# A change to a kernel

A Trainium2 kernel in Tile for eight cores. Each change is traced through the code before it is run; then its result is given, and at the end why.

## The reference

~~~python
import numpy as np
import jax
import jax.numpy as jnp
def _softmax(x, axis=-1):
    return jax.nn.softmax(x, axis=axis)
def _gelu(x):
    return jax.nn.gelu(x, approximate=True)
def _silu(x):
    return jax.nn.silu(x)
def _sigmoid(x):
    return jax.nn.sigmoid(x)
def _layernorm(x, axis=-1, eps=1e-05):
    m = jnp.mean(x, axis=axis, keepdims=True)
    v = jnp.var(x, axis=axis, keepdims=True)
    return (x - m) / jnp.sqrt(v + eps)
def _scatter_add(tgt, idx, src, axis=0):
    return tgt.at[idx].add(src)
def _segment_sum(src, seg, n):
    return jax.ops.segment_sum(src, seg, n)
kernel_name = 'mk_flamingo_gated_d1_seqx_r4_27bb30'
def setup_float32(seed: int=0):
    np.random.seed(seed)
    _w = jnp.asarray
    def _rec_inputs():
        import jax
        import jax.numpy as jnp
        _rk = jax.random.key(0)
        x = 7.22e-05 + 1 * jax.random.normal(jax.random.fold_in(_rk, 1), (16, 256, 256), jnp.float32)
        _lenS = 256 - jax.random.randint(jax.random.fold_in(_rk, 7), (16,), 0, max(1, 256 // 4) + 1, jnp.int32)
        _lenS2 = 256 - jax.random.randint(jax.random.fold_in(_rk, 8), (16,), 0, max(1, 256 // 4) + 1, jnp.int32)
        _ctx_1024P = jax.random.normal(jax.random.fold_in(_rk, 11), (16, 16, 256), jnp.float32)
        _ctx_1024c = jax.random.dirichlet(jax.random.fold_in(_rk, 511), 0.3 * jnp.ones((16,), jnp.float32), (16, 256))
        _ctx_1024t = jnp.einsum('bsk,bkd->bsd', _ctx_1024c, _ctx_1024P)
        _ctx_1024t = _ctx_1024t * jax.lax.rsqrt(jnp.mean(jnp.square(_ctx_1024t)) + 1e-12) * 0.953939
        ctx_1024 = 4.13588e-05 + 0.999923 * (_ctx_1024t + 0.3 * jax.random.normal(jax.random.fold_in(_rk, 611), (16, 256, 256), jnp.float32))
        _g = jax.random.normal(jax.random.fold_in(_rk, 9001), (2, 1), jnp.float32)
        _g = jnp.sign(_g) * jnp.maximum(jnp.abs(_g), 1.0) + (_g == 0) * 1.0
        g_xattn = _g[0]
        g_ffn = _g[1]
        return (x, ctx_1024, g_xattn, g_ffn)
    x, ctx_1024, g_xattn, g_ffn = _rec_inputs()
    def _L0_xattn_setup():
        import jax, jax.numpy as jnp
        import numpy as np
        import math
        BSZ, SEQ, DIM, NHEADS = (4, 512, 256, 16)
        HEAD_DIM = DIM // NHEADS
        key = jax.random.key(0)
        ks = jax.random.split(key, 7)
        s = 1.0 / math.sqrt(DIM)
        return {'q': jax.random.normal(ks[0], (BSZ, SEQ, DIM), jnp.float32), 'k': jax.random.normal(ks[1], (BSZ, SEQ, DIM), jnp.float32), 'v': jax.random.normal(ks[2], (BSZ, SEQ, DIM), jnp.float32), 'wq': jax.random.normal(ks[3], (DIM, DIM), jnp.float32) * s, 'wk': jax.random.normal(ks[4], (DIM, DIM), jnp.float32) * s, 'wv': jax.random.normal(ks[5], (DIM, DIM), jnp.float32) * s, 'wo': jax.random.normal(ks[6], (DIM, DIM), jnp.float32) * s}
    _L0_xattn_all = _L0_xattn_setup()
    _L0_xattn_in = {k: v for k, v in _L0_xattn_all.items() if k in ('wq', 'wk', 'wv', 'wo')}
    del _L0_xattn_all
    def _L0_ffn_setup():
        import jax, jax.numpy as jnp
        import numpy as np
        B, S, D_MODEL, D_FF, E, R, TOP_K = (4, 512, 256, 1024, 8, 16, 2)
        key = jax.random.key(0)
        ks = jax.random.split(key, 9)
        sd = 1.0 / np.sqrt(D_MODEL)
        return {'hidden_states': jax.random.normal(ks[0], (B, S, D_MODEL), jnp.float32), 'wi': jax.random.normal(ks[1], (D_FF, D_MODEL), jnp.float32) * sd, 'bi': jax.random.normal(ks[2], (D_FF,), jnp.float32) * 0.01, 'wo': jax.random.normal(ks[3], (D_MODEL, D_FF), jnp.float32) * (1.0 / np.sqrt(D_FF)), 'bo': jax.random.normal(ks[4], (D_MODEL,), jnp.float32) * 0.01, 'lora_A': jax.random.normal(ks[5], (E, R, D_MODEL), jnp.float32) * sd, 'lora_B': jax.random.normal(ks[6], (E, D_FF, R), jnp.float32) * 0.02, 'gate_w': jax.random.normal(ks[7], (E, D_MODEL), jnp.float32) * sd, 'gate_b': jax.random.normal(ks[8], (E,), jnp.float32) * 0.01}
    _L0_ffn_all = _L0_ffn_setup()
    _L0_ffn_in = {k: v for k, v in _L0_ffn_all.items() if k in ('wi', 'bi', 'wo', 'bo', 'lora_A', 'lora_B', 'gate_w', 'gate_b')}
    del _L0_ffn_all
    return {'x': x, 'ctx_1024': ctx_1024, 'g_xattn': g_xattn, 'g_ffn': g_ffn, 'L0_xattn_wq': _L0_xattn_in['wq'], 'L0_xattn_wk': _L0_xattn_in['wk'], 'L0_xattn_wv': _L0_xattn_in['wv'], 'L0_xattn_wo': _L0_xattn_in['wo'], 'L0_ffn_wi': _L0_ffn_in['wi'], 'L0_ffn_bi': _L0_ffn_in['bi'], 'L0_ffn_wo': _L0_ffn_in['wo'], 'L0_ffn_bo': _L0_ffn_in['bo'], 'L0_ffn_lora_A': _L0_ffn_in['lora_A'], 'L0_ffn_lora_B': _L0_ffn_in['lora_B'], 'L0_ffn_gate_w': _L0_ffn_in['gate_w'], 'L0_ffn_gate_b': _L0_ffn_in['gate_b']}
def reference_float32(x, ctx_1024, g_xattn, g_ffn, L0_xattn_wq, L0_xattn_wk, L0_xattn_wv, L0_xattn_wo, L0_ffn_wi, L0_ffn_bi, L0_ffn_wo, L0_ffn_bo, L0_ffn_lora_A, L0_ffn_lora_B, L0_ffn_gate_w, L0_ffn_gate_b):
    import jax
    import jax.numpy as jnp
    def _L0_xattn_ref(q, k, v, wq, wk, wv, wo):
        import jax, jax.numpy as jnp
        import numpy as np
        import math
        BSZ, SEQ, DIM, NHEADS = (4, 512, 256, 16)
        HEAD_DIM = DIM // NHEADS
        bsz, seqlen, _ = q.shape
        xq = (q @ wq.T).reshape(bsz, seqlen, NHEADS, HEAD_DIM).transpose(0, 2, 1, 3)
        xk = (k @ wk.T).reshape(bsz, seqlen, NHEADS, HEAD_DIM).transpose(0, 2, 1, 3)
        xv = (v @ wv.T).reshape(bsz, seqlen, NHEADS, HEAD_DIM).transpose(0, 2, 1, 3)
        scores = jnp.einsum('bhqd,bhkd->bhqk', xq, xk) / math.sqrt(HEAD_DIM)
        causal = jnp.tril(jnp.ones((seqlen, seqlen), dtype=bool))
        scores = jnp.where(causal[None, None], scores, -jnp.inf)
        attn = jax.nn.softmax(scores.astype(jnp.float32), axis=-1).astype(xq.dtype)
        out = jnp.einsum('bhqk,bhkd->bhqd', attn, xv)
        out = out.transpose(0, 2, 1, 3).reshape(bsz, seqlen, NHEADS * HEAD_DIM)
        return out @ wo.T
    def _L0_ffn_ref(hidden_states, wi, bi, wo, bo, lora_A, lora_B, gate_w, gate_b):
        import jax, jax.numpy as jnp
        import numpy as np
        B, S, D_MODEL, D_FF, E, R, TOP_K = (4, 512, 256, 1024, 8, 16, 2)
        logits = jnp.einsum('bsd,ed->bse', hidden_states, gate_w) + gate_b
        scores = jax.nn.softmax(logits, axis=-1)
        top_v, top_i = jax.lax.top_k(scores, TOP_K)
        val_sum = top_v.sum(axis=-1)
        out = jnp.zeros_like(hidden_states)
        for e in range(E):
            count = (top_i == e).sum(axis=-1).astype(hidden_states.dtype)
            gate = count * val_sum
            inter = jnp.einsum('bsd,fd->bsf', hidden_states, wi) + bi + jnp.einsum('bsr,fr->bsf', jnp.einsum('bsd,rd->bsr', hidden_states, lora_A[e]), lora_B[e])
            h = jax.nn.relu(inter)
            expert_out = jnp.einsum('bsf,df->bsd', h, wo) + bo
            out = out + gate[..., None] * expert_out
        return out
    x = x + jnp.tanh(g_xattn[0]) * _L0_xattn_ref(_layernorm(x, axis=-1), ctx_1024, ctx_1024, L0_xattn_wq, L0_xattn_wk, L0_xattn_wv, L0_xattn_wo)
    x = x + jnp.tanh(g_ffn[0]) * _L0_ffn_ref(_layernorm(x, axis=-1), L0_ffn_wi, L0_ffn_bi, L0_ffn_wo, L0_ffn_bo, L0_ffn_lora_A, L0_ffn_lora_B, L0_ffn_gate_w, L0_ffn_gate_b)
    return x
_drawn_inputs = setup_float32
def setup_float32(seed=0):
    import zlib
    import numpy as np
    out = dict(_drawn_inputs(seed))
    spreads = {}
    factors = {'L0_ffn_bi': 8.0, 'L0_ffn_bo': 7.302, 'L0_ffn_gate_b': 8.0}
    for name, (base, spread) in spreads.items():
        noise = np.random.default_rng([zlib.crc32(name.encode()), seed]).standard_normal(out[name].shape)
        drawn = base * np.exp(spread * noise) if base else spread * noise
        out[name] = jnp.asarray(drawn.astype(out[name].dtype))
    for name, factor in factors.items():
        out[name] = (out[name] * factor).astype(out[name].dtype)
    return out
def setup_inputs():
    return {k: jnp.asarray(v).astype(jnp.bfloat16) for k, v in setup_float32(0).items()}
def reference(**inputs):
    out = reference_float32(**{k: v.astype(jnp.float32) for k, v in inputs.items()})
    return jax.tree.map(lambda v: v.astype(jnp.bfloat16), out)
~~~

## The kernel

This version passes the check below. Parts that the changes do not touch are left out, as marked.

~~~python
from concourse import mybir, bass
from concourse.libnrt import (
    PhysicalAddress,
    get_dma_mask_from_physical,
    logical_to_physical_core_id,
)
from concourse.masks import make_identity
ET = mybir.EngineType
ALU = mybir.AluOpType
ACTF = mybir.ActivationFunctionType
AX = mybir.AxisListType
BF = mybir.dt.bfloat16
# ... lines 13 to 16 left out
SCALE = 0.25
class Sched:
    LAT = {"PE": 0.1, "ACT": 0.17, "DVE": 0.17, "POOL": 0.17}
    SAME = {"PE": 0.0, "ACT": 0.1, "DVE": 0.13, "POOL": 0.1}
    def __init__(self):
# ... lines 22 to 31 stand in the diff
        n = len(self.ops)
        preds = [set() for _ in range(n)]
        lastw, readers = {}, {}
        for i, (alts, rd, wr) in enumerate(self.ops):
            for r in rd:
                if r in lastw:
                    preds[i].add(lastw[r])
            for w in wr:
                if w in lastw:
                    preds[i].add(lastw[w])
                preds[i].update(readers.get(w, ()))
            for r in rd:
                readers.setdefault(r, set()).add(i)
# ... lines 45 to 48 left out
        succ = [[] for _ in range(n)]
        for i in range(n):
            for p in preds[i]:
                succ[p].append(i)
# ... lines 53 to 59 stand in the diff
        avail = {i for i in range(n) if not left[i]}
        eng, end, order = {}, {}, []
        while avail:
            cand = []
            for i in avail:
                for k, (e, d, fn) in enumerate(self.ops[i][0]):
# ... lines 66 to 68 left out
                    cand.append((max(t, free[e]), -prio[i], d, i, k, e))
            first = min(cand)
            near = [c for c in cand if c[5] == first[5] and c[0] <= first[0] + self.WAIT]
            st, _, d, i, k, e = min(near, key=lambda c: (c[1], c[0]))
            order.append((st, len(order), e, self.ops[i][0][k][2], i))
            eng[i], end[i] = e, st + d
            free[e] = st + d
            avail.discard(i)
            for j in succ[i]:
                left[j] -= 1
                if not left[j]:
                    avail.add(j)
# ... lines 81 to 83 left out
        for bk in banks:
            uses[bk] = sorted(
                (start[i], end[i], bk in self.ops[i][1]) for i in range(n)
                if bk in self.ops[i][1] or bk in self.ops[i][2])
# ... lines 88 to 94 stand in the diff
                        nxt = [u for u in uses[bk] if u[0] > pe_t]
                        if all(u[1] + 0.05 <= pe_t for u in prev) and nxt and not nxt[0][2] and (
                                nxt[0][0] >= st - 1e-6):
                            self.plan.append((None, lambda bk=bk, k=k: fill(bk, k)))
                            break
                pe_t = end[i]
            self.plan.append((i, fn))
        self.total = max(end.values())
    def emit(self, until=None):
        while self.plan:
            i, fn = self.plan.pop(0)
            fn()
            if i is not None and i == until:
                return
# ... lines 109 to 111 left out
def kernel(tc, ins, outs):
# ... lines 113 to 115 left out
    cd = ins["ctx_1024"][:, :, :].flatten_outer_dims()
    V, A, G, PE, SP = nc.vector, nc.scalar, nc.gpsimd, nc.tensor, nc.sync
    pool_ctx = (
        tc.manual_schedule(),
# ... lines 120 to 138 stand in the diff
            return view[n].bitcast(BF)[:, 0:512].rearrange("p (a f) -> p a f", a=2)
        qT = sb([128, 2, 512], BF, "qT")
        kE = sb([128, 2, 512], BF, "kE")
        kO = sb([128, 2, 512], BF, "kO")
        vaug = sb([128, 4, 16, 17], BF, "vaug")
# ... lines 144 to 149 stand in the diff
        loraT = sb([128, 2, 128], BF, "loraT")
        gxf = sb([128, 2], BF, "gxf")
        gwn = sb([8, 256], BF, "gwn")
        gb = sb([1, 8], BF, "gb")
        lB = sb([128, 8, 8, 16], BF, "lB")
        lB2 = sb([128, 8, 8, 16], BF, "lB2")
        bin_ = sb([8, 128], BF, "bin")
        bo = sb([1, 256], BF, "bo")
        ident = sb([128, 128], BF, "ident")
        tg = sb([128, 2], F32, "tg")
        io8 = sb([128, 8], F32, "io8")
        ones1 = sb([1, 128], BF, "ones1")
# ... lines 162 to 167 left out
        bic = sb([128, 8], F32, "bic")
        nbic = sb([128, 8], F32, "nbic")
        bib = sb([128, 8], BF, "bib")
        Ball = sb([128, 1024], BF, "Ball")
        cvec = sb([1, 256], BF, "cvec")
        res = [sb([128, 2, 256], BF, f"res{b}") for b in range(2)]
        gat = [sb([128, 7, 512], BF, f"gat{b}") for b in range(2)]
# ... lines 175 to 181 left out
        A.activation(out=warm_a[:], in_=warm_a[:], func=ACTF.Exp)
# ... lines 183 to 196 left out
        G.dma_start(out=gxf[:, 0:1], in_=ins["g_xattn"][:].partition_broadcast(128))
        G.dma_start(out=gxf[:, 1:2], in_=ins["g_ffn"][:].partition_broadcast(128))
        G.memset(vaug[:, :, :, 16:17], 1.0)
        G.dma_start(out=gwn[:], in_=ins["L0_ffn_gate_w"][:, :])
        G.dma_start(out=gb[:], in_=ins["L0_ffn_gate_b"][:].unsqueeze(0))
        G.dma_start(out=bin_[:], in_=ins["L0_ffn_bi"][:].rearrange("(c p) -> c p", p=128))
        G.dma_start(out=bo[:], in_=ins["L0_ffn_bo"][:].unsqueeze(0))
        G.iota(io8[:], pattern=[[1, 8]], base=0, channel_multiplier=0,
               allow_small_or_imprecise_dtypes=True)
        G.memset(ones1[:], 1.0)
        V.tensor_scalar(out=m_o[:], in0=pid_i[:], scalar1=4, scalar2=1,
                        op0=ALU.logical_shift_right, op1=ALU.bitwise_and)
        V.tensor_copy(maskO[:], m_o[:])
        V.tensor_scalar(out=maskE[:], in0=maskO[:], scalar1=-1.0, scalar2=1.0,
                        op0=ALU.mult, op1=ALU.add)
        for n, t in dict(ident=1.1, maskO=1.2, maskE=1.3, x0=3.6, x1=4.2, ctx=3.3, wk=4.45, wq=5.25,
                         wv=6.4, wo=7.6, lora=8.5, lB=10.6, wi=13.0, fwo=14.8, gxf=4.0, gwn=4.6,
                         gb=5.0, bin=5.5, bo=6.0, io8=4.5, ones1=4.6, vones=2.5, warm=0.6).items():
            sched.ready(n, t)
# ... lines 216 to 231 stand in the diff
                    for dk in range(2):
# ... lines 233 to 248 stand in the diff
            op([("DVE", 0.07, lambda: V.tensor_scalar(
                out=hv[:], in0=mv[:, :, 1], scalar1=EPS, scalar2=0.5, op0=ALU.add,
                op1=ALU.mult))], [f"mv{tag}0", f"mv{tag}1"], [f"hv{tag}"])
# ... lines 252 to 289 stand in the diff
        def k_part(b, bk):
            cs = slice(256 * b, 256 * b + 256)
            proj_T(wT["wk"], "wk", ctxT[:, :, cs], ["ctx"], bk)
            for m, k, n in ((maskE, kE, "E"), (maskO, kO, "O")):
                op([("ACT", 0.57, lambda m=m, k=k: A.activation(
                        out=k[:, :, cs], in_=f2(bk), func=ACTF.Copy, scale=m[:, 0:1])),
                    ("DVE", 0.66, lambda m=m, k=k: V.tensor_scalar(
                        out=k[:, :, cs], in0=f2(bk), scalar1=m[:, 0:1], scalar2=None,
                        op0=ALU.mult))][b : b + 1],
                   [bk, "mask" + n], [f"k{n}{b}"])
        def q_part(b, b1, b2_):
            cs = slice(256 * b, 256 * b + 256)
            transposes(xn[b], [f"xn{b}"], b1)
            evac([b1], [f"xnTa{b}"], xnTa[b][:], b2(b1), 512, dve_only=True, bf=True)
            proj_T(wT["wq"], "wq", xnTa[b], [f"xnTa{b}"], b2_)
# ... lines 305 to 317 stand in the diff
        Pt = [sb([128, 2, 3, 128], BF, f"P{i}") for i in range(8)]
        def score_group(n):
            b, g = divmod(n, 8)
            mt, par, jj = g >> 2, (g >> 1) & 1, g & 1
            q0 = 256 * b
            kk, kn = ((kE, "kE"), (kO, "kO"))[par]
            S = f"S{n % 2}"
            sc = bank[S]
            P = Pt[n % 8]
            def fn():
                for c0, c1, ko, qo in ((0, 256, 0, 0), (256, 384, 128, 128)):
                    for i in range(2):
# ... lines 330 to 339 stand in the diff
               [f"P{n % 8}"], [f"P{n % 8}"])
        def pv_group(n):
            b, g = divmod(n, 8)
            mt, par, jj = g >> 2, (g >> 1) & 1, g & 1
            P = Pt[n % 8]
            def fn():
                for i in range(2):
                    h = mt * 8 + 2 * (2 * jj + i) + par
                    c = slice(17 * h, 17 * h + 17)
                    PE.matmul(view["O0"][:, c], lhsT=P[:, i, 0, :], rhs=vaug[:, 2 * b, h, :],
                              start=True, stop=True)
                    PE.matmul(view["O1"][:, c], lhsT=P[:, i, 1, :], rhs=vaug[:, 2 * b, h, :],
# ... lines 352 to 358 stand in the diff
                for dk in range(2):
                    PE.transpose(pg[:, 8 * dk : 8 * dk + 8], gwn[:, 128 * dk : 128 * dk + 128],
                                 ident[0:8, 0:8])
                PE.transpose(pg[:, 16:24], bin_[:], ident[0:8, 0:8])
            op([("PE", 0.15, fn)], ["gwn", "bin", "ident"], [bk])
            op([("DVE", 0.07, lambda: V.tensor_copy(
                AG[:, :, 128:136], pg[:, 0:16].rearrange("p (a b) -> p a b", a=2)))],
               [bk], ["AG"])
            op([("DVE", 0.07, lambda: V.tensor_copy(bib[:], pg[:, 16:24]))], [bk], ["bib"])
            op([("DVE", 0.135, lambda: V.tensor_copy(AG[:, :, 0:128], loraT[:]))],
               ["lora"], ["AG"])
            op([("DVE", 0.07, lambda: V.tensor_copy(bic[:], bib[:]))], ["bib"], ["bic"])
            op([("DVE", 0.07, lambda: V.tensor_scalar(
                out=nbic[:], in0=bib[:], scalar1=-1.0, scalar2=None, op0=ALU.mult))],
               ["bib"], ["nbic"])
        def prep_B(bk):
# ... lines 375 to 396 stand in the diff
        def post(b, B):
            on = sb([128, 2, 256], BF, f"on{b}")
            rc = sb([128, 2, 16], F32, f"rc{b}")
            oT = sb([128, 2, 256], BF, f"oT{b}")
            x1 = sb([128, 2, 256], F32, f"x1{b}")
            mv = sb([128, 2, 2], F32, f"mvf{b}")
            xnf = sb([128, 2, 256], BF, f"xnf{b}")
            po = [view[n][:, 0:272].rearrange("p (h d) -> p h d", d=17) for n in ("O0", "O1")]
            for q in range(2):
                op([("DVE", 0.165, lambda q=q: V.reciprocal(rc[:, q, :], po[q][:, :, 16]))],
                   [f"O{q}"], [f"rc{b}{q}"])
            for q in range(2):
                op([("DVE", 0.335, lambda q=q: V.tensor_tensor(
                    out=on[:, q, :].rearrange("p (h d) -> p h d", d=16), in0=po[q][:, :, 0:16],
                    in1=rc[:, q, :].unsqueeze(2).broadcast_to([128, 16, 16]), op=ALU.mult))],
# ... lines 412 to 429 stand in the diff
            transposes(xnf, [f"xnf{b}"], B[0])
            evac([B[0]], [f"xnT{b}"], xnT[:], b2(B[0]), 512, bf=True)
            gp = view[B[1]][:, 0:272].rearrange("p (t f) -> p t f", t=2)
            def fn():
                for t in range(2):
                    for dk in range(2):
                        PE.matmul(gp[:, t, :], lhsT=xnT[:, dk, 128 * t : 128 * t + 128],
                                  rhs=AG[:, dk, :], start=(t == 0 and dk == 0), stop=False,
# ... lines 438 to 445 stand in the diff
                    for k in range(2):
                        ft = 2 * pr + k
                        for dk in range(2):
                            PE.matmul(pas[pr][:, k, :], lhsT=wiT[:, dk, 128 * ft : 128 * ft + 128],
                                      rhs=xnT[:, dk, :], start=(k == 0 and dk == 0), stop=False,
                                      skip_group_check=True)
                mm_op([f"xnT{b}", "wi"], [pan[pr]], 1024, fn)
# ... lines 453 to 460 left out
            for t in range(2):
                op([("DVE", 0.073, lambda t=t: V.max(out=srt[:, t, :], in_=gp[:, t, 128:136]))],
                   [B[1]], [f"srt{b}{t}"])
# ... lines 464 to 467 left out
            op([("DVE", 0.07, lambda: V.tensor_copy(idf[:], idx[:, :, 0:2]))],
               [f"idx{b}"], [f"idf{b}"])
            op([("DVE", 0.1, lambda: V.tensor_tensor(
                out=oh[:], in0=io8[:].unsqueeze(1).unsqueeze(1).broadcast_to([128, 2, 2, 8]),
                in1=idf[:].unsqueeze(3).broadcast_to([128, 2, 2, 8]), op=ALU.is_equal))],
               [f"idf{b}", "io8"], [f"oh{b}"])
            op([("DVE", 0.085, lambda: V.tensor_tensor(
                out=oh[:, :, 1, :], in0=oh[:, :, 1, :], in1=oh[:, :, 0, :], op=ALU.subtract))],
               [f"oh{b}"], [f"oh{b}"])
            for t in range(2):
                op([("DVE", 0.335, lambda t=t: V.tensor_tensor(
                    out=tt[:, t],
                    in0=gp[:, t, 0:128].rearrange("p (e r) -> p e r", r=16).unsqueeze(1)
                        .broadcast_to([128, 2, 8, 16]),
                    in1=oh[:, t].unsqueeze(3).broadcast_to([128, 2, 8, 16]), op=ALU.mult))],
                   [B[1], f"oh{b}"], [f"tt{b}"])
            def fn():
                for w in range(2):
                    for t in range(2):
                        PE.transpose(b2(B[0])[:, w, 128 * t : 128 * t + 128],
                                     tt[:, t, w].rearrange("p e r -> p (e r)"), ident[:])
# ... lines 489 to 492 left out
            gv = sb([128, 2], F32, f"gv{b}")
            op([("DVE", 0.09, lambda: V.tensor_tensor(
                out=ds[:], in0=srt[:], in1=srt[:, :, 0:1].broadcast_to([128, 2, 8]),
                op=ALU.subtract))], [f"srt{b}0", f"srt{b}1"], [f"ds{b}"])
            op([("ACT", 0.11, lambda: A.activation(out=es[:], in_=ds[:], func=ACTF.Exp))],
               [f"ds{b}"], [f"es{b}"])
            op([("DVE", 0.09, lambda: V.tensor_reduce(out=sm[:], in_=es[:], axis=AX.X,
                                                      op=ALU.add))], [f"es{b}"], [f"sm{b}"])
            op([("DVE", 0.07, lambda: V.tensor_tensor(out=s2[:], in0=es[:, :, 0],
                                                      in1=es[:, :, 1], op=ALU.add))],
               [f"es{b}"], [f"s2{b}"])
            op([("DVE", 0.08, lambda: V.reciprocal(sm[:], sm[:]))], [f"sm{b}"], [f"sm{b}"])
            op([("DVE", 0.13, lambda: V.scalar_tensor_tensor(
                out=gv[:], in0=s2[:], scalar=tg[:, 1:2], in1=sm[:], op0=ALU.mult,
                op1=ALU.mult))], [f"s2{b}", f"sm{b}", "tg"], [f"gv{b}"])
            hs = sb([128, 8, 256], BF, f"hs{b}")
            h1 = sb([128, 8, 256], BF, f"h1{b}")
            py = f2(B[1])
            def bmm(pr, w):
                def fn():
                    for k in range(2):
                        ft = 2 * pr + k
# ... lines 515 to 544 stand in the diff
                        for t in range(2):
                            PE.matmul(py[:, t, :], lhsT=hs[:, ft, 128 * t : 128 * t + 128],
# ... lines 547 to 562 stand in the diff
        score_group(1)
        k_part(1, "M1")
        q_part(1, "M0", "M1")
        v_part(1, "M0")
# ... lines 567 to 569 left out
        for n in range(16):
            if n + 2 < 16:
                score_group(n + 2)
            pv_group(n)
            if n == 7:
# ... lines 575 to 581 stand in the diff
        ffn(1, ("O0", "O1"), x1_1, xnf_1)
        def fill(bk, k):
            for _ in range(k):
# ... lines 585 to 594 stand in the diff
                    base = arm.logical - rank
                    dst = logical_to_physical_core_id(base)
                    dpa = PhysicalAddress.from_phys(dst)
                    if rank:
                        mask = get_dma_mask_from_physical(int(arm), dst)
                        cc.remote_dma(gat[b][:, rank - 1, :],
                                      res[b][:].rearrange("p t f -> p (t f)"),
                                      remote_sem=cc.sems[b], pid=dpa.pnc,
                                      routing_id=dpa.rid, dma_engine_mask=mask)
                    else:
# ... lines 605 to 610 left out
                        SP.dma_start(out=ov[b][:, 0], in_=res[b][:])
                        cc.wait_inc(cc.sems[b], tot, acquire=[gat[b][:]])
                        for t in range(2):
                            SP.dma_start(
                                out=ov[b][:, 1:8, t],
# ... lines 616 to 618 stand in the diff
~~~

## The check

Each version is built for the chip and then run in the instruction-level simulator with its race detector on. The run must end, and the outputs must be finite and agree with the reference within bounds. A version can fail by a data race, a semaphore race, a deadlock, NaN or inf, wrong values, a read of memory that it has not written, or a refusal by the build. The simulator fills memory that was never written with NaN and refuses most reads of bytes that still belong to an earlier tile. Tile gives a tile its slot at its first write; tiles of one tag take their slots in the order in which the code first writes them, while other ready work may be reordered; a deadlock over slots is found when the kernel is built.

## Change 1, to the kernel above

~~~diff
--- before.py
+++ after.py
@@ -22,10 +22,13 @@
         self.ops = []
         self.at = {}
         self.free = {}
+        self.boost = {}
     def ready(self, name, t):
         self.at[name] = t
-    def op(self, alts, reads, writes):
+    def op(self, alts, reads, writes, urgent=False):
         self.ops.append((alts, list(reads), list(writes)))
+        if urgent:
+            self.boost[len(self.ops) - 1] = 30.0
     WAIT = 0.16
     FILL = 0.11
     def run(self, banks, fill):
@@ -53,7 +56,8 @@
         prio = [0.0] * n
         for i in reversed(range(n)):
             d = min(a[1] for a in self.ops[i][0])
-            prio[i] = d + 0.15 + max((prio[j] for j in succ[i]), default=0.0)
+            prio[i] = max(self.boost.get(i, 0.0),
+                          d + 0.15 + max((prio[j] for j in succ[i]), default=0.0))
         rel = [max((self.at.get(r, 0.0) for r in self.ops[i][1]), default=0.0) for i in range(n)]
         free = dict(self.free)
         left = [len(preds[i]) for i in range(n)]
@@ -88,7 +92,7 @@
         self.plan, pe_t = [], self.free["PE"]
         for st, _, e, fn, i in order:
             if e == "PE":
-                k = int((st - pe_t - 0.03) / self.FILL)
+                k = int((st - pe_t - 0.03) / (self.FILL if st > 5.0 else 0.18))
                 if k > 0:
                     for bk in banks:
                         prev = [u for u in uses[bk] if u[0] < st and u[0] <= pe_t]
@@ -120,19 +124,30 @@
         tc.sbuf_pool(name="cst", bufs=1),
         tc.psum_pool(name="ps", bufs=1),
     )
+    s_pool = [tc.psum_pool(name="sc", bufs=1)]
     with pool_ctx[0], pool_ctx[1] as cp, pool_ctx[2] as pp:
         sched = Sched()
         def sb(shape, dtype, name):
             return cp.tile(shape, dtype, name=name)
         bank = {}
+        sp_ = s_pool[0].__enter__()
         for n in ("S0", "S1"):
-            bank[n] = pp.tile([128, 2, 512], F32, name=n)
+            bank[n] = sp_.tile([128, 2, 512], F32, name=n)
         for n in ("O0", "O1", "M0", "M1"):
             bank[n] = pp.tile([128, 512], F32, name=n)
         view = {n: bank[n][:] for n in ("O0", "O1", "M0", "M1")}
         for n in ("S0", "S1"):
             view[n + "a"] = bank[n][:, 0, :]
             view[n + "b"] = bank[n][:, 1, :]
+        exps_left = [16]
+        def single_banks():
+            if len(s_pool) == 1:
+                assert exps_left[0] == 0
+                s_pool[0].__exit__(None, None, None)
+                s_pool.append(tc.psum_pool(name="ff", bufs=1))
+                q = s_pool[1].__enter__()
+                for n in ("S0a", "S0b", "S1a", "S1b"):
+                    view[n] = q.tile([128, 512], F32, name=n)[:]
         def f2(n):
             return view[n].rearrange("p (a f) -> p a f", a=2)
         def b2(n):
@@ -144,6 +159,7 @@
         xt = sb([128, 4, 256], BF, "xt")
         ctxT = sb([128, 2, 512], BF, "ctxT")
         wT = {n: sb([128, 2, 256], BF, f"{n}T") for n in ("wk", "wq", "wv", "wo")}
+        wog = sb([128, 2, 256], BF, "wog")
         wiT = sb([128, 2, 1024], BF, "wiT")
         fwoT = sb([128, 8, 256], BF, "fwoT")
         AG = sb([128, 2, 136], BF, "AG")
@@ -216,16 +232,15 @@
         sched.free = {"PE": 0.7, "ACT": 3.0, "DVE": 1.4, "POOL": 4.7}
         op = sched.op
         def evac(r, w, fn_out, fn_in, cols, act_only=False, dve_only=False, bf=False):
-            d = 0.33 if bf else 0.33 * cols / 256
             alts = []
             if not dve_only:
-                alts.append(("ACT", 0.14 + 0.00083 * cols + 0.05, lambda: A.copy(out=fn_out, in_=fn_in)))
+                alts.append(("ACT", 0.05 + 0.00084 * cols, lambda: A.copy(out=fn_out, in_=fn_in)))
             if not act_only:
-                alts.append(("DVE", 0.07 + (0.0006 if bf else 0.00115) * cols,
+                alts.append(("DVE", 0.33 if bf else 0.6,
                              lambda: V.tensor_copy(fn_out, fn_in)))
             op(alts, r, w)
         def mm_op(r, w, cols, fn):
-            op([("PE", cols * 0.00055 + 0.02, fn)], r, w)
+            op([("PE", cols * 0.00052 + 0.01, fn)], r, w)
         def transposes(src, r, bk):
             def fn():
                 for t in range(2):
@@ -233,16 +248,20 @@
                         PE.transpose(b2(bk)[:, dk, 128 * t : 128 * t + 128],
                                      src[:, t, 128 * dk : 128 * dk + 128], ident[:])
             mm_op(r + ["ident"], [bk], 512, fn)
-        def ln(src_t, src_n, mean_var, out, outn, tag, act_t1):
+        def ln(src_t, src_n, mean_var, out, outn, tag, act_t1, norm_t=None, norm_n=None,
+               between=None):
+            norm_t, norm_n = norm_t or src_t, norm_n or src_n
             st = [sb([128, 6], F32, f"st{tag}{t}") for t in range(2)]
             hv = sb([128, 2], F32, f"hv{tag}")
             y = sb([128, 2], F32, f"y{tag}")
             c = sb([128, 2], F32, f"c{tag}")
-            nb = sb([128, 2], F32, f"nb{tag}")
+            nb = sb([128, 2], F32, f"nb{tag}") if act_t1 else None
             mv = mean_var
             for t in range(2):
                 op([("DVE", 0.335, lambda t=t: V.bn_stats(out=st[t][:], in_=src_t(t)))],
                    [src_n[t]], [f"st{tag}{t}"])
+            if between:
+                between()
             for t in range(2):
                 op([("DVE", 0.075, lambda t=t: V.bn_aggr(out=mv[:, t, :], in_=st[t][:]))],
                    [f"st{tag}{t}"], [f"mv{tag}{t}"])
@@ -252,38 +271,36 @@
             op([("DVE", 0.07, lambda: V.tensor_scalar(
                 out=y[:].bitcast(I32), in0=hv[:].bitcast(I32), scalar1=-0.5,
                 scalar2=1597463007.0 - 4194304.0, op0=ALU.mult, op1=ALU.add))],
-               [f"hv{tag}"], [f"y{tag}0", f"y{tag}1"])
+               [f"hv{tag}"], [f"y{tag}"])
             for _ in range(2):
-                for t in range(2):
-                    s_ = slice(t, t + 1)
-                    op([("DVE", 0.07, lambda s_=s_: V.tensor_scalar(
-                        out=c[:, s_], in0=y[:, s_], scalar1=hv[:, s_], scalar2=y[:, s_],
-                        op0=ALU.mult, op1=ALU.mult))], [f"y{tag}{t}", f"hv{tag}"], [f"c{tag}{t}"])
-                for t in range(2):
-                    s_ = slice(t, t + 1)
-                    op([("DVE", 0.07, lambda s_=s_: V.tensor_scalar(
-                        out=y[:, s_], in0=c[:, s_], scalar1=-1.5, scalar2=y[:, s_],
-                        op0=ALU.add, op1=ALU.mult))], [f"c{tag}{t}"], [f"y{tag}{t}"])
+                op([("DVE", 0.07, lambda: V.tensor_tensor(out=c[:], in0=y[:], in1=y[:],
+                                                          op=ALU.mult))], [f"y{tag}"], [f"c{tag}"])
+                op([("DVE", 0.07, lambda: V.tensor_tensor(out=c[:], in0=c[:], in1=hv[:],
+                                                          op=ALU.mult))],
+                   [f"c{tag}", f"hv{tag}"], [f"c{tag}"])
+                op([("DVE", 0.07, lambda: V.scalar_tensor_tensor(
+                    out=y[:], in0=c[:], scalar=-1.5, in1=y[:], op0=ALU.add, op1=ALU.mult))],
+                   [f"c{tag}", f"y{tag}"], [f"y{tag}"])
             for t in range(2):
-                dve = ("DVE", 0.26, lambda t=t: V.tensor_scalar(
-                    out=out[:, t, :], in0=src_t(t), scalar1=mv[:, t, 0:1],
+                dve = ("DVE", 0.32 if act_t1 else 0.26, lambda t=t: V.tensor_scalar(
+                    out=out[:, t, :], in0=norm_t(t), scalar1=mv[:, t, 0:1],
                     scalar2=y[:, t : t + 1], op0=ALU.subtract, op1=ALU.mult))
                 if t and act_t1:
                     op([("DVE", 0.07, lambda: V.scalar_tensor_tensor(
                         out=nb[:, 1:2], in0=mv[:, 1, 0:1], scalar=-1.0, in1=y[:, 1:2],
-                        op0=ALU.mult, op1=ALU.mult))], [f"y{tag}1", f"mv{tag}1"], [f"nb{tag}"])
-                    op([("ACT", 0.36, lambda: A.activation(
-                        out=out[:, 1, :], in_=src_t(1), func=ACTF.Identity, bias=nb[:, 1:2],
-                        scale=y[:, 1:2]))], [f"y{tag}1", f"nb{tag}", src_n[1]], [outn])
+                        op0=ALU.mult, op1=ALU.mult))], [f"y{tag}", f"mv{tag}1"], [f"nb{tag}"])
+                    op([("ACT", 0.49, lambda: A.activation(
+                        out=out[:, 1, :], in_=norm_t(1), func=ACTF.Identity, bias=nb[:, 1:2],
+                        scale=y[:, 1:2]))], [f"y{tag}", f"nb{tag}", norm_n[1]], [outn])
                 else:
-                    op([dve], [f"y{tag}{t}", f"mv{tag}{t}", src_n[t]], [outn])
+                    op([dve], [f"y{tag}", f"mv{tag}{t}", norm_n[t]], [outn])
         def proj_T(w, wn, rhs, r, bk):
-            def fn():
-                for mt in range(2):
+            for mt in range(2):
+                def fn(mt=mt):
                     for dk in range(2):
                         PE.matmul(f2(bk)[:, mt, :], lhsT=w[:, dk, 128 * mt : 128 * mt + 128],
                                   rhs=rhs[:, dk, :], start=(dk == 0), stop=(dk == 1))
-            mm_op([wn] + r, [bk], 1024, fn)
+                mm_op([wn] + r + ([bk] if mt else []), [bk], 512, fn)
         mvx = [sb([128, 2, 2], F32, f"mvx{b}") for b in range(2)]
         xn = [sb([128, 2, 256], BF, f"xna{b}") for b in range(2)]
         xnTa = [sb([128, 2, 256], BF, f"xnTa{b}") for b in range(2)]
@@ -305,13 +322,13 @@
             evac([b2_], [f"q{b}"], qT[:, :, cs], f2(b2_), 512, act_only=(b == 0),
                  dve_only=(b == 1))
         def v_part(b, bk):
-            def fn():
-                for t in range(2):
+            for t in range(2):
+                def fn(t=t):
                     for dk in range(2):
                         o = 256 * b + 128 * t
                         PE.matmul(f2(bk)[:, t, :], lhsT=ctxT[:, dk, o : o + 128],
                                   rhs=wT["wv"][:, dk, :], start=(dk == 0), stop=(dk == 1))
-            mm_op(["ctx", "wv"], [bk], 1024, fn)
+                mm_op(["ctx", "wv"] + ([bk] if t else []), [bk], 512, fn)
             op([("DVE", 0.6, lambda: V.tensor_copy(
                 vaug[:, 2 * b : 2 * b + 2, :, 0:16],
                 f2(bk).rearrange("p t (h d) -> p t h d", d=16)))], [bk, "vones"], [f"v{b}"])
@@ -330,10 +347,12 @@
                         r = slice(32 * (2 * jj + i), 32 * (2 * jj + i) + 32)
                         PE.matmul(sc[:, i, c0:c1], lhsT=kk[r, mt, q0 + ko : q0 + ko + 128],
                                   rhs=qT[r, mt, q0 + qo : q0 + 256], start=True, stop=True)
-            op([("PE", 0.33, fn)], [f"{kn}{b}", f"q{b}"], [S + "a", S + "b"])
-            op([("ACT", 0.69, lambda: A.activation(
-                out=P[:].rearrange("p i c f -> p i (c f)"), in_=sc[:, :, 0:384],
-                func=ACTF.Exp, scale=SCALE))], [S + "a", S + "b"], [f"P{n % 8}"])
+            op([("PE", 0.25, fn)], [f"{kn}{b}", f"q{b}"], [S + "a", S + "b"])
+            def fe():
+                exps_left[0] -= 1
+                A.activation(out=P[:].rearrange("p i c f -> p i (c f)"), in_=sc[:, :, 0:384],
+                             func=ACTF.Exp, scale=SCALE)
+            op([("ACT", 0.69, fe)], [S + "a", S + "b"], [f"P{n % 8}"])
             op([("POOL", 0.58, lambda: G.affine_select(
                 out=P[:, :, 0::2, :], in_=P[:, :, 0::2, :], compare_op=ALU.is_ge, fill=0.0,
                 base=0, pattern=[[0, 2], [0, 2], [1, 128]], channel_multiplier=-1))],
@@ -352,7 +371,7 @@
                               start=True, stop=False)
                     PE.matmul(view["O1"][:, c], lhsT=P[:, i, 2, :], rhs=vaug[:, 2 * b + 1, h, :],
                               start=False, stop=True)
-            op([("PE", 0.2, fn)], [f"P{n % 8}", f"v{b}"], ["O0", "O1"])
+            op([("PE", 0.16, fn)], [f"P{n % 8}", f"v{b}"] + (["O0", "O1"] if g else []), ["O0", "O1"])
         def prep_gate(bk):
             pg = view[bk].bitcast(BF)
             def fn():
@@ -375,22 +394,25 @@
             op([("DVE", 0.34, lambda: V.tensor_copy(
                 lB2[:].rearrange("p fi e r -> p e fi r"), lB[:]))], ["lB"], ["lB2"])
             pB = view[bk].bitcast(BF).rearrange("p (fi q) -> p fi q", fi=8)
-            def fn():
-                for fi in range(8):
-                    PE.transpose(pB[:, fi, :], lB2[:, fi].rearrange("p e r -> p (e r)"), ident[:])
-            mm_op(["lB2", "ident"], [bk], 1024, fn)
+            for f0 in (0, 4):
+                def fn(f0=f0):
+                    for fi in range(f0, f0 + 4):
+                        PE.transpose(pB[:, fi, :], lB2[:, fi].rearrange("p e r -> p (e r)"),
+                                     ident[:])
+                mm_op(["lB2", "ident"] + ([bk] if f0 else []), [bk], 512, fn)
             for hh in range(2):
                 op([("DVE", 0.6, lambda hh=hh: V.tensor_copy(
                     Ball[:, 512 * hh : 512 * hh + 512].rearrange("q (p fi) -> q p fi", fi=8),
                     pB[:, :, 64 * hh : 64 * hh + 64].rearrange("q fi p -> q p fi")))],
                    [bk], ["Ball"])
+        NPOOL = 1
         def prep_c(bk):
             pc = view[bk][0:1, 0:256]
-            def fn():
-                for ft in range(8):
-                    PE.matmul(pc, lhsT=bib[:, ft : ft + 1], rhs=fwoT[:, ft, :],
-                              start=(ft == 0), stop=(ft == 7))
-            mm_op(["bib", "fwo"], [bk], 2048, fn)
+            fts = range(2 * NPOOL, 8)
+            for ft in fts:
+                mm_op(["bib", "fwo"] + ([bk] if ft > fts[0] else []), [bk], 256,
+                      lambda ft=ft: PE.matmul(pc, lhsT=bib[:, ft : ft + 1], rhs=fwoT[:, ft, :],
+                                              start=(ft == fts[0]), stop=(ft == 7)))
             op([("DVE", 0.34, lambda: V.scalar_tensor_tensor(
                 out=cvec[:], in0=bo[:], scalar=2.0, in1=pc, op0=ALU.mult, op1=ALU.add))],
                [bk, "bo"], ["cvec"])
@@ -412,18 +434,22 @@
                    [f"O{q}", f"rc{b}{q}"], [f"on{b}"])
             transposes(on, [f"on{b}"], B[0])
             evac([B[0]], [f"oT{b}"], oT[:], b2(B[0]), 512, bf=True)
+            def fnx():
+                for q in range(2):
+                    PE.matmul(f2(B[1])[:, q, :], lhsT=ident[:], rhs=xt[:, 2 * b + q, :],
+                              start=(q == 0), stop=False, skip_group_check=True)
+            mm_op([f"x{b}", "ident"], [B[1]], 512, fnx)
             def fn():
                 for q in range(2):
                     for mt in range(2):
                         PE.matmul(f2(B[1])[:, q, :], lhsT=oT[:, mt, 128 * q : 128 * q + 128],
-                                  rhs=wT["wo"][:, mt, :], start=(mt == 0), stop=(mt == 1))
-            mm_op([f"oT{b}", "wo"], [B[1]], 1024, fn)
-            for t in range(2):
-                op([("DVE", 0.396, lambda t=t: V.scalar_tensor_tensor(
-                    out=x1[:, t, :], in0=f2(B[1])[:, t, :], scalar=tg[:, 0:1],
-                    in1=xt[:, 2 * b + t, :], op0=ALU.mult, op1=ALU.add))],
-                   [B[1], "tg", f"x{b}"], [f"x1{b}{t}"])
-            ln(lambda t: x1[:, t, :], [f"x1{b}0", f"x1{b}1"], mv, xnf, f"xnf{b}", f"f{b}", True)
+                                  rhs=wog[:, mt, :], start=False, stop=(mt == 1),
+                                  skip_group_check=True)
+            mm_op([f"oT{b}", "wog", B[1]], [B[1]], 1024, fn)
+            ln(lambda t: f2(B[1])[:, t, :], [B[1], B[1]], mv, xnf, f"xnf{b}", f"f{b}", True,
+               lambda t: x1[:, t, :], [f"x1{b}", f"x1{b}"],
+               lambda: op([("ACT", 0.48, lambda: A.copy(out=x1[:], in_=f2(B[1])))],
+                          [B[1], f"stf{b}0", f"stf{b}1"], [f"x1{b}"]))
             return x1, xnf
         def ffn(b, B, x1, xnf):
             xnT = sb([128, 2, 256], BF, f"xnTf{b}")
@@ -438,8 +464,12 @@
                                   skip_group_check=True)
                     PE.matmul(gp[:, t, 128:136], lhsT=ones1[:], rhs=gb[:], start=False, stop=True,
                               skip_group_check=True)
-            mm_op([f"xnT{b}", "AG", "ones1", "gb"], [B[1]], 620, fn)
-            pas = [view[n].rearrange("p (k f) -> p k f", k=2) for n in ("S0a", "S0b", "S1a", "S1b")]
+            op([("PE", 0.6, fn)], [f"xnT{b}", "AG", "ones1", "gb"], [B[1]])
+            class Pas:
+                def __getitem__(self, pr):
+                    single_banks()
+                    return view[("S0a", "S0b", "S1a", "S1b")[pr]].rearrange("p (k f) -> p k f", k=2)
+            pas = Pas()
             pan = ("S0a", "S0b", "S1a", "S1b")
             for pr in range(4):
                 def fn(pr=pr):
@@ -515,30 +545,35 @@
                         PE.matmul(pas[pr][:, k, :], lhsT=Ball[:, 128 * ft : 128 * ft + 128],
                                   rhs=tT[:, w, :], start=False, stop=True, skip_group_check=True)
                 mm_op([f"tT{b}", "Ball", pan[pr]], [pan[pr]], 512, fn)
+            h2 = sb([128, 2 * NPOOL, 256], BF, f"h2{b}")
             for pr in range(4):
                 bmm(pr, 0)
                 for k in range(2):
                     ft = 2 * pr + k
                     op([("ACT", 0.36, lambda ft=ft, pr=pr, k=k: A.activation(
                             out=h1[:, ft, :], in_=pas[pr][:, k, :], func=ACTF.Relu,
-                            bias=bic[:, ft : ft + 1])),
-                        ("DVE", 0.4, lambda ft=ft, pr=pr, k=k: V.tensor_scalar(
-                            out=h1[:, ft, :], in0=pas[pr][:, k, :], scalar1=bic[:, ft : ft + 1],
-                            scalar2=0.0, op0=ALU.add, op1=ALU.max))],
-                       [pan[pr], "bic"], [f"h1{b}{ft}"])
+                            bias=bic[:, ft : ft + 1]))], [pan[pr], "bic"], [f"h1{b}{ft}"])
             for pr in range(4):
                 bmm(pr, 1)
                 for k in range(2):
                     ft = 2 * pr + k
-                    op([("DVE", 0.396, lambda ft=ft, pr=pr, k=k: V.scalar_tensor_tensor(
-                        out=hs[:, ft, :], in0=pas[pr][:, k, :], scalar=nbic[:, ft : ft + 1],
-                        in1=h1[:, ft, :], op0=ALU.max, op1=ALU.add))],
-                       [pan[pr], "nbic", f"h1{b}{ft}"], [f"hs{b}{ft}"])
+                    if pr < NPOOL:
+                        op([("ACT", 0.36, lambda ft=ft, pr=pr, k=k: A.activation(
+                            out=h2[:, ft, :], in_=pas[pr][:, k, :], func=ACTF.Relu,
+                            bias=bic[:, ft : ft + 1]))], [pan[pr], "bic"], [f"h2{b}{ft}"])
+                        op([("POOL", 0.55, lambda ft=ft: G.tensor_tensor(
+                            out=hs[:, ft, :], in0=h1[:, ft, :], in1=h2[:, ft, :], op=ALU.add))],
+                           [f"h1{b}{ft}", f"h2{b}{ft}"], [f"hs{b}{ft}"])
+                    else:
+                        op([("DVE", 0.396, lambda ft=ft, pr=pr, k=k: V.scalar_tensor_tensor(
+                            out=hs[:, ft, :], in0=pas[pr][:, k, :], scalar=nbic[:, ft : ft + 1],
+                            in1=h1[:, ft, :], op0=ALU.max, op1=ALU.add))],
+                           [pan[pr], "nbic", f"h1{b}{ft}"], [f"hs{b}{ft}"])
             def fn0():
                 for t in range(2):
                     PE.matmul(py[:, t, :], lhsT=ones1[:], rhs=cvec[:], start=(t == 0), stop=False,
                               skip_group_check=True)
-            mm_op(["ones1", "cvec"], [B[1]], 512, fn0)
+            op([("PE", 0.37, fn0)], ["ones1", "cvec"], [B[1]])
             for pr in range(4):
                 def fn(pr=pr):
                     for ft in (2 * pr, 2 * pr + 1):
@@ -547,16 +582,29 @@
                                       rhs=fwoT[:, ft, :], start=False, stop=(ft == 7),
                                       skip_group_check=True)
                 mm_op([f"hs{b}{2 * pr}", f"hs{b}{2 * pr + 1}", "fwo", B[1]], [B[1]], 1024, fn)
-            for t in range(2):
-                op([("DVE", 0.396, lambda t=t: V.scalar_tensor_tensor(
-                    out=res[b][:, t, :], in0=py[:, t, :], scalar=gv[:, t : t + 1],
-                    in1=x1[:, t, :], op0=ALU.mult, op1=ALU.add))],
-                   [B[1], f"gv{b}", f"x1{b}{t}"], [f"res{b}"])
+            if b == 0:
+                yg = sb([128, 2, 256], F32, "yg")
+                for t in range(2):
+                    op([("ACT", 0.36, lambda t=t: A.activation(
+                        out=yg[:, t, :], in_=py[:, t, :], func=ACTF.Copy,
+                        scale=gv[:, t : t + 1]))], [B[1], f"gv{b}"], [f"yg{t}"])
+                    op([("POOL", 0.6, lambda t=t: G.tensor_tensor(
+                        out=res[b][:, t, :], in0=yg[:, t, :], in1=x1[:, t, :], op=ALU.add))],
+                       [f"yg{t}", f"x1{b}"], [f"res{b}"])
+            else:
+                for t in range(2):
+                    op([("DVE", 0.396, lambda t=t: V.scalar_tensor_tensor(
+                        out=res[b][:, t, :], in0=py[:, t, :], scalar=gv[:, t : t + 1],
+                        in1=x1[:, t, :], op0=ALU.mult, op1=ALU.add))],
+                       [B[1], f"gv{b}", f"x1{b}"], [f"res{b}"])
         ln(lambda t: xt[:, t, :], ["x0", "x0"], mvx[0], xn[0], "xn0", "x0", False)
         k_part(0, "S1a")
         q_part(0, "M0", "M1")
         op([("ACT", 0.1, lambda: A.activation(out=tg[:], in_=gxf[:], func=ACTF.Tanh))],
            ["gxf"], ["tg"])
+        op([("DVE", 0.33, lambda: V.tensor_scalar(out=wog[:], in0=wT["wo"][:], scalar1=tg[:, 0:1],
+                                                  scalar2=None, op0=ALU.mult))],
+           ["tg", "wo"], ["wog"])
         ln(lambda t: xt[:, 2 + t, :], ["x1", "x1"], mvx[1], xn[1], "xn1", "x1", False)
         v_part(0, "M0")
         score_group(0)
@@ -575,7 +623,8 @@
                 x1_0, xnf_0 = post(0, ("M0", "M1"))
         for b in range(2):
             op([("DVE", 0.07, lambda b=b: V.tensor_copy(gat[b][0:1, 0, 0:1],
-                                                        x1_0[0:1, 0, 0:1]))], ["x100"], [f"gat{b}"])
+                                                        x1_0[0:1, 0, 0:1]))], ["x10"], [f"gat{b}"], urgent=True)
+        opened = len(sched.ops) - 1
         ffn(0, ("M0", "M1"), x1_0, xnf_0)
         last0 = len(sched.ops) - 1
         x1_1, xnf_1 = post(1, ("O0", "O1"))
@@ -585,10 +634,11 @@
                 PE.matmul(view[bk][:, 0:192], lhsT=warm[:, 0:128], rhs=warm[:, 0:192], start=True,
                           stop=True, skip_group_check=True)
         sched.run(list(view), fill)
-        sched.emit(last0)
+        sched.emit(opened)
         ov = out.rearrange("(r b t p) f -> b p r t f", r=8, b=2, t=2)
         with tc.collective(replica_groups=[list(range(8))], shared_outs=[g[:] for g in gat],
                            sems=2) as cc:
+            sched.emit(last0)
             for b in range(2):
                 for arm in tc.SwitchCoreId([ET.Pool, ET.SP], n=128):
                     rank = arm.logical % 8
@@ -616,3 +666,4 @@
                                 in_=gat[b][:].rearrange("p r (t f) -> p r t f", t=2)[:, :, t])
                 if b == 0:
                     sched.emit()
+        s_pool[1].__exit__(None, None, None)
~~~

### Trace

1. Hunks in order.
 - `Sched` gains `boost`. `op(..., urgent=True)` sets a priority floor of 30, and the fill divisor is 0.18 before 5 µs.
 - S0/S1 move to a PSUM pool "sc". `single_banks()` closes it and opens "ff" with four one-bank tiles.
 - New SBUF tile `wog`. `evac` and `mm_op` costs change.
 - `ln` gets `norm_t`, `between` and a joint Newton step under one name `y{tag}`.
 - `proj_T`, `v_part`, `prep_B` and `prep_c` are split into several ops. `score_group` counts exps. `pv_group` reads O0/O1 when g > 0.
 - `prep_c` skips ft 0 and 1.
 - `post` adds x by an identity matmul into B[1], then `wog`. ACT copies the sum to x1.
 - `ffn` reads `pas` late. ft 0 and 1 go through `h2` and a Pool add. The output for b=0 goes through `yg` and a Pool add.
 - The gat writes become urgent. `emit(opened)` comes before the collective and `emit(last0)` inside it. "ff" is closed at the end.

2. PSUM space. "sc" holds S0 and S1, each 2×512 fp32 = 4 KiB = two banks. pp holds O0, O1, M0 and M1, one bank each. The total is 4+4 = 8 banks. After the swap "ff" takes four banks where "sc" had four. It fits exactly, and only if "sc" is closed first; `s_pool[0].__exit__` stands before the new pool is entered.

3. Can the swap happen too early? `single_banks` runs when a wi matmul of ffn is emitted, through `pas[pr]`, and asserts `exps_left[0] == 0`. The first matmul writes S0a, so the dependency graph orders it behind exp 14 (S0) but not behind exp 15 (S1). Only the schedule decides.
 - The matmul also needs `xnT0`. After exp 7 that chain is: affine_select 0.58, pv 0.16, two reciprocals 0.33, two multiplies 0.67, transposes 0.28, evacuation about 0.33, wo matmuls 0.54, bn_stats 0.67, aggr 0.15, then hv, y and six Newton ops with 0.13 between neighbours, about 1.6. The norm, transposes and evacuation follow, over 1.2. With hand-over latencies this is 7 to 8 µs.
 - Exps 8 to 15 need 8×0.69 = 5.5 µs of ACT, plus about 1.5 µs of ACT work for `post`. The boost raises `post` up to the x1 copy above them, but the ACT share of `post` is small, and ACT is otherwise idle while DVE runs its chain.
 - Exp 15 therefore probably starts before `xnT0` exists. The plan follows start time, so exp 15 would be emitted first. The margin is modest; a miss would be an assertion at the build.

4. Does anything hold an old S view after the swap? `sc = bank[S]` is captured early, but only scores and exps use it, and all exps are emitted by then. `k_part` on S1a calls `f2(bk)` inside its lambda. `fill` reads `view[bk]` when emitted, so it gets whichever tile is current. bmm and the Relu lambdas index `pas[pr]` at emission. `py` and `gp` are captured, but on M1 or O1, which do not move. The banks given to prep_gate, prep_B and prep_c stand in lines left out.

5. Reuse of the banks: the new tiles' first writes come from wi matmuls (start at k=0, dk=0) or from a fill. Tile orders a released tile's accessors before the next owner of its bytes, so exp 15's read precedes them.

6. Accumulation in `post`. `fnx` starts with q=0, `start=True`. The PSUM page of the Trainium skill says this clears the written bits of the whole bank on the written quadrants, so q=1 with start False overwrites. The wog matmuls then all use start False and add onto x. No other start may fall in between. A fill into M1 needs `not nxt[0][2]`, and the next use, fn, lists B[1] among its reads, so the fill is barred. For b=1, B[1] is O1: fnx writes it after the reciprocal and multiply that read O1, through `readers`.

7. Split groups. `proj_T` with mt=1 restarts the same bank after the mt=0 group has ended. Its start clears bits, not data, so mt=0's columns survive. The second op lists `[bk]` as read, so no fill comes between, and the evacuation depends on the last writer. v_part, prep_B and prep_c have the same form. prep_c starts at ft = 2 and stops at 7, one chain.

8. `wog`: it reads `tg`, written by the Tanh op listed just before, and `wT["wo"]`, ready as "wo". The value is x + o·(tanh g · wo), with one extra bf16 rounding of a weight. That is harmless.

9. Newton in `ln`: hv = (v+eps)/2. Each pass gives (y²·hv − 1.5)·y, which flips the sign; two passes restore it. That is correct. `nb` is None only where act_t1 is False, and its use is under `if t and act_t1`.

10. Names. Tag `f0` gives `stf00` and `stf01`, and the copy reads `f"stf{b}0"` and `f"stf{b}1"`. They match. x1 is written under `x10`/`x11`, and the norm, res and gat ops read those. The input name "x1" differs. bn_stats on DVE and the copy on ACT read the same bank M1, which would collide if concurrent; the st dependencies and Tile's bank tracking order them.

11. Bias arithmetic. The DVE form gives relu(z+bi) − bi + h1, so cvec must add bi·fwo for ft 2 to 7. For ft 0 and 1, `hs = h1 + h2` carries both full Relus, so no correction is due; `range(2 * NPOOL, 8)` agrees. h2 has 2 rows and is indexed 0 and 1. bmm(pr,1) writes the bank after h1's reads.

12. Pool operands: h1, h2, hs, yg, x1 and res are all in SBUF, so the ban on GpSimd in PSUM is kept. ACT Copy takes `gv[:, t:t+1]` as a per-partition scale, fp32, written before under `gv0`.

13. The kernel's local writes to gat must come before it opens, since remote cores write there. `opened` is the index of the b=1 write; is b=0's emitted earlier? Both become available with `x10`, with equal priority 30 and equal time, so `min` takes the first in set iteration. Consecutive small integers normally come out ascending, so b=0 goes first. An inversion would leave gat[0] written inside the collective, a possible race, but nothing printed indicates one.

14. `last0` is now the Pool add for t=1. It writes `res0` after t=0 by the write-write edge, so both halves are emitted before the sends. Work for b=1 queued on Pool behind the b=0 arms waits on them, but the sends of b=0 need none of the b=1 work queued behind them, so no cycle is visible. "ff" is entered inside the collective and closed after it; pp closes later still.

15. Weighing: no certain fault was met. The riskiest access is the first wi matmul into the new S0a, closed by `assert exps_left[0] == 0` with the schedule estimate of step 3. The remaining doubts are that assert and the tie of step 13. The forecast is a pass.

Verdict before the run: it passes the check (chance of passing: 77 in 100).

### Result

The version passed the check.

## Why change 1 passed

A near version produced NaN or inf:

~~~text
concourse.bass_interp.WorkerFailure: Worker process crashed during simulation: 1 (exit code 1), 2 (exit code 1), 3 (exit code 1), 4 (exit code 1), 5 (exit code 1), 6 (exit code 1), 7 (exit code 1), 8 (exit code 1)
Worker 1 raised bass_rust.NonfiniteError: rc1_233 has 8192 nonfinite elements, 25%
(The other workers' errors are in this exception's `raised`, and on stderr.)
~~~

From that version to this one (the hunks that bear on the fault; 11 others are left out):

~~~diff
--- before.py
+++ after.py
@@ -355,5 +372,5 @@
                     PE.matmul(view["O1"][:, c], lhsT=P[:, i, 2, :], rhs=vaug[:, 2 * b + 1, h, :],
                               start=False, stop=True)
-            op([("PE", 0.16, fn)], [f"P{n % 8}", f"v{b}"], ["O0", "O1"])
+            op([("PE", 0.16, fn)], [f"P{n % 8}", f"v{b}"] + (["O0", "O1"] if g else []), ["O0", "O1"])
         def prep_gate(bk):
             pg = view[bk].bitcast(BF)
~~~

The easiest place to break is O0 and O1 while heads accumulate in them. Each `pv_group` writes only its two heads' 17 columns, so earlier heads must stay intact until the reciprocals. The planner drops warm-up matmuls into `view[bk][:, 0:192]` when the bank's next use is not a read: `nxt and not nxt[0][2]`. That rule comes from the code.

The near version listed O0 and O1 only as writes, so between two groups the planner took them for free banks. Columns 0 to 191 hold the denominators of heads 0 to 10 (head h at 17h+16), and `rc1` is exactly the reciprocal of such columns for b=1. The message reports 25% nonfinite (its count, 8192, is that share of the 128×16×16 elements that the multiply reads of `rc1` for one bank), which fits 4 of that bank's 16 denominator columns: likely a fill after the first two groups, heads 0, 2, 4 and 6. `warm` being zero, hence infinite reciprocals, is likely; its memset is left out.

`(["O0", "O1"] if g else [])` makes every later group a reader, so no fill goes before it; g = 0 may still follow a fill. The first kernel also listed only writes there; nothing in its dependency lists protected it, only a schedule without such a gap. The pool swap moves only the S banks and leaves O0 and O1 where they were; the 11 other hunks between the two versions are not printed, and none is needed to explain the message.

On a chip. No chip run of this version is shown, and a pass in the simulator leaves that open.

The trace in hindsight. The forecast was right. No step closed the deciding risk: step 1 noted that `pv_group` reads O0/O1 "when g > 0", but nothing followed it up. Steps 6 and 7 used the same fill rule, "the fill is barred", for `fnx` and the split groups, and did not apply it to the heads. The result settles step 3's doubt: the assert did not fire. No race was reported over step 13's tie. Step 3 rested on a schedule estimate, step 13 on a guess at set order, and step 4 left prep banks to unseen lines.

To carry over. When a scheduler inserts filler writes into banks whose next listed use is not a read, check that every operation adding columns to a partly filled bank also lists that bank as read.
